# A change to a kernel

A Trainium2 kernel in raw Bass. Each change is traced through the code before it is run; then its result is given, and at the end why.

## The inputs

From the reference program:

~~~python
kernel_name = 'mk_decoder_postln_d1_seqx_r8_474e57'
~~~

The reference program's inputs, by name, type and shape:

~~~text
x: float32 [8, 128, 512]
ctx_4096: float32 [8, 128, 512]
L0_attn_Wq: float32 [512, 512]
L0_attn_Wk: float32 [512, 128]
L0_attn_Wv: float32 [512, 128]
L0_attn_Wo: float32 [512, 512]
L0_xattn_Wq: float32 [512, 4096]
L0_xattn_Wk: float32 [512, 512]
L0_xattn_Wv: float32 [512, 512]
L0_xattn_Wo: float32 [4096, 512]
L0_ffn_gate_w: float32 [8, 512]
L0_ffn_base_w: float32 [512, 512]
L0_ffn_base_b: float32 [512]
L0_ffn_lora_A: float32 [8, 16, 512]
L0_ffn_lora_B: float32 [8, 512, 16]
~~~

## The kernel

This version passes the check below. Parts that the changes do not touch are left out, as marked.

~~~python
from contextlib import ExitStack
import concourse.bass as bass
from concourse import mybir
F32 = mybir.dt.float32
F32R = mybir.dt.float32r
BF16 = mybir.dt.bfloat16
I32 = mybir.dt.int32
U32 = mybir.dt.uint32
ALU = mybir.AluOpType
ACT = mybir.ActivationFunctionType
AX_X = mybir.AxisListType.X
P = 128
B, T, D = 8, 128, 512
C = D // P
H, KV, HD = 32, 8, 16
GS = H // KV
HALF = HD // 2
KD = KV * HD
UN = 4
UH = H // UN
VW = HD + 2
# ... lines 22 to 26 left out
E, R, TOPK = 8, 16, 2
ER = E * R
# ... lines 29 to 31 left out
C_COS, C_SIN, C_NSIN, C_IOTA = 0, HD, HD + HALF, HD + 2 * HALF
C_N = C_IOTA + E
def post_ln_decoder(nc, x, context, sa_wq, sa_wk, sa_wv, sa_wo, xa_wq, xa_wk, xa_wv, xa_wo,
                    gate_w, base_w, base_b, lora_a, lora_b, table, mask, out):
    with ExitStack() as ctx:
        def sbuf(name, shape, dt=F32, scope=ctx):
            return scope.enter_context(nc.sbuf_tensor(name, shape, dt))
        def sem(name):
            return ctx.enter_context(nc.semaphore(name))
        bank = [ctx.enter_context(nc.psum_tensor(f"bank{i}", [P, 512], F32)) for i in range(6)]
        score_banks = ctx.enter_context(nc.psum_tensor("score_banks", [P, 2, 512], F32))
        y = sbuf("y", [P, B, D])
# ... lines 44 to 55 left out
        xwo_raw = sbuf("xwo_raw", [P, 2, D])
# ... lines 57 to 59 left out
        cx_raw = sbuf("cx_raw", [P, 2, D])
        vfm = sbuf("vfm", [P, 2, 4 * T])
        pa = ExitStack()
        wqh = sbuf("wqh", [P, C, D], F32R, pa)
        wql = sbuf("wql", [P, C, D], F32R, pa)
        wkvh = sbuf("wkvh", [P, C, 2 * KD], F32R, pa)
        wkvl = sbuf("wkvl", [P, C, 2 * KD], F32R, pa)
        wraw = sbuf("wraw", [P, C * (2 * D + 2 * KD)], F32, pa)
        wq_raw = wraw[:, 0:C * D].rearrange("p (c n) -> p c n", c=C)
        wkv_raw = wraw[:, C * D:C * (D + 2 * KD)].rearrange("p (c n) -> p c n", c=C)
        wo_raw = wraw[:, C * (D + 2 * KD):].rearrange("p (c n) -> p c n", c=C)
        xin = sbuf("xin", [P, D], F32, pa)
        xth = sbuf("xth", [P, C, T], F32R, pa)
        xtl = sbuf("xtl", [P, C, T], F32R, pa)
        rot1 = sbuf("rot1", [P, H + KV, HD], F32, pa)
        rot2 = sbuf("rot2", [P, H + KV, HD], F32, pa)
        roped = sbuf("roped", [P, H + KV, HD], F32, pa)
        qs = sbuf("qs", [P, H, 2, 2, HD], F32R, pa)
        ks = sbuf("ks", [P, KV, 4, 2, HD], F32R, pa)
        vnext = sbuf("vnext", [P, KV, HD], F32, pa)
        qt = sbuf("qt", [P, H // 2, T], F32R, pa)
        kt = sbuf("kt", [P, KV, T], F32R, pa)
        woh = sbuf("woh", [P, C, D], F32R, pa)
        wol = sbuf("wol", [P, C, D], F32R, pa)
        vaug = sbuf("vaug", [P, KV, VW], F32, pa)
        probs = sbuf("probs", [P, 2, UH, T], F32, pa)
# ... lines 86 to 92 stand in the diff
        xnorm = sbuf("xnorm", [P, D], F32, pa)
        pa.close()
        pb = ExitStack()
        cxh = sbuf("cxh", [P, C, B * T], F32R, pb)
        cxl = sbuf("cxl", [P, C, B * T], F32R, pb)
        kh = sbuf("kh", [P, B, KEYS], F32R, pb)
# ... lines 99 to 103 left out
        xwoh = sbuf("xwoh", [P, 2, 2, D], F32R, pb)
        xwol = sbuf("xwol", [P, 2, 2, D], F32R, pb)
# ... lines 106 to 116 left out
        gate_raw = sbuf("gate_raw", [E, D], F32, pc)
        bias = sbuf("bias", [P, D], F32, pc)
        bwh = sbuf("bwh", [P, C, D], F32R, pc)
        bwl = sbuf("bwl", [P, C, D], F32R, pc)
        agh = sbuf("agh", [P, C, ER + E], F32R, pc)
        agl = sbuf("agl", [P, C, ER + E], F32R, pc)
        lbh = sbuf("lbh", [P, D], F32R, pc)
        lbl = sbuf("lbl", [P, D], F32R, pc)
        lwh = sbuf("lwh", [P, 2, P], F32R, pc)
        lwl = sbuf("lwl", [P, 2, P], F32R, pc)
        lowg = sbuf("lowg", [P, B, ER + E], F32, pc)
        wlow = sbuf("wlow", [P, B, ER], F32, pc)
# ... lines 129 to 132 left out
        gates = sbuf("gates", [P, TOPK, B, E], F32, pc)
# ... lines 134 to 136 left out
        la_raw, lb_raw = lora_raw[:, 0:D], lora_raw[:, D:2 * D]
        consts_in = sem("consts_in")
        ident_made = sem("ident_made")
        wq_in, wkv_in, wo_in = sem("wq_in"), sem("wkv_in"), sem("wo_in")
        w_hi, w_lo, wq_hi, wq_split = sem("w_hi"), sem("w_lo"), sem("wq_hi"), sem("wq_split")
        x_in, xres_in = sem("x_in"), sem("xres_in")
        xt_ready, xt_hi, xt_split = sem("xt_ready"), sem("xt_hi"), sem("xt_split")
        q_ready, kv_ready = sem("q_ready"), sem("kv_ready")
        roped_q, roped_k, q_hi, k_hi, q_lo, k_lo = (sem(n) for n in ("roped_q", "roped_k", "q_hi", "k_hi", "q_lo", "k_lo"))
        v_copied, v_set = sem("v_copied"), sem("v_set")
        stack_ready, stack_act, stack_dve = sem("stack_ready"), sem("stack_act"), sem("stack_dve")
        scores_ready, max_ready, exp_done = sem("scores_ready"), sem("max_ready"), sem("exp_done")
        pt_ready, pt_copied = sem("pt_ready"), sem("pt_copied")
        pv_ready, attn_set = sem("pv_ready"), sem("attn_set")
        at_ready, at_hi, at_split = sem("at_ready"), sem("at_hi"), sem("at_split")
        proj_ready, y_added, normed, y_set = sem("proj_ready"), sem("y_added"), sem("normed"), sem("y_set")
        x1_ready, x1_hi, x1_split = sem("x1_ready"), sem("x1_hi"), sem("x1_split")
        dve_chain = sem("dve_chain")
        xwq_in, xwo_in, xwkv_in = sem("xwq_in"), sem("xwo_in"), sem("xwkv_in")
        xw_hi, xwq_split, xwo_split, xwkv_split = sem("xw_hi"), sem("xwq_split"), sem("xwo_split"), sem("xwkv_split")
        cx_in = (sem("cx_in0"), sem("cx_in1"))
        cx_ready, cx_hi, cx_split = sem("cx_ready"), sem("cx_hi"), sem("cx_split")
        k_done, v_done, xk_hi, xk_split = sem("k_done"), sem("v_done"), sem("xk_hi"), sem("xk_split")
        vfm_copied, vt_ready, xv_hi, xv_split = sem("vfm_copied"), sem("vt_ready"), sem("xv_hi"), sem("xv_split")
        xq_done, xq_hi, xq_split = sem("xq_done"), sem("xq_hi"), sem("xq_split")
        xs_done, xmax_ready, xexp_done, xp_normed = sem("xs_done"), sem("xmax_ready"), sem("xexp_done"), sem("xp_normed")
        xpt_ready, xpt_hi, xpt_split = sem("xpt_ready"), sem("xpt_hi"), sem("xpt_split")
# ... lines 164 to 170 stand in the diff
        lw_ready, lw_hi, lw_split = sem("lw_ready"), sem("lw_hi"), sem("lw_split")
        ff_ready, ff_added, out_set = sem("ff_ready"), sem("ff_added"), sem("out_set")
        stored = sem("stored")
        block = ctx.enter_context(nc.Block())
        TM, QB, KVB, CT, TP = bank[0], bank[1], bank[2], bank[3], (bank[4], bank[5])
        SC = score_banks
        XQ, XT, XO, XY = (bank[1], bank[2]), bank[0], bank[3], (bank[4], bank[5])
        FX, FG, FY = (XQ[1], XQ[0]), (XT, XO), (SC[:, 0, :], SC[:, 1, :], bank[4][:], bank[5][:])
# ... lines 179 to 182 left out
        NF = C + 3
        HB = B // 2
        LATE = 2 * NQ - AHEAD
        KV_STEPS = {LATE: (("k", 0),), LATE + 1: (("v", 0),), LATE + 2: (("k", 1), ("t", 0)), LATE + 3: (("v", 1),),
                    LATE + 4: (("t", 1), ("k", 2))}
        KV_BANK = {("k", 0): XQ[0], ("k", 1): XQ[0], ("k", 2): XQ[0], ("k", 3): XQ[0],
                   ("v", 0): XQ[1], ("v", 1): XQ[0], ("v", 2): XQ[1], ("v", 3): XQ[1],
                   ("t", 0): XQ[1], ("t", 1): XQ[1], ("t", 2): XT, ("t", 3): XT}
        FW_STEPS = {LATE: (0,), LATE + 1: (1,), LATE + 2: (2, 3), LATE + 3: (4, 5), LATE + 4: (6,)}
# ... lines 192 to 195 left out
        STACK = (QB, KVB, TM)
# ... lines 197 to 199 left out
        def chunked(ap):
            return ap[:, :].rearrange("p (c n) -> p c n", c=C)
# ... lines 202 to 204 left out
        def _(sp):
# ... lines 206 to 242 left out
            for c in range(C):
                sp.dma_start(lb_raw[:, c * ER:(c + 1) * ER].rearrange("p (e r) -> p e r", e=E),
# ... lines 245 to 247 left out
            sp.dma_start(bias[:], base_b.rearrange("(o n) -> o n", o=1).to_broadcast([P, D])).then_inc(bias_in, 16)
# ... lines 249 to 253 left out
            for b in range(B):
                sp.wait_ge(out_set, b + 1)
# ... lines 256 to 258 left out
        def _(pool):
# ... lines 260 to 265 left out
            pool.memset(vaug[:, :, HD:HD + 1], 1.0).then_inc(ident_made, 1)
            pool.wait_ge(ident_made, 5)
            pool.tensor_copy(identb[:], ident[:]).then_inc(ident_made, 1)
            def low_parts(b):
                pool.wait_ge(q_hi, b + 1)
                pool.tensor_tensor(qs[:, :, 1, :, :], roped[:, 0:H, :].unsqueeze(2).to_broadcast([P, H, 2, HD]),
                                   qs[:, :, 0, :, :].bitcast(F32), ALU.subtract).then_inc(q_lo, 1)
                pool.wait_ge(k_hi, b + 1)
                pool.tensor_tensor(ks[:, :, :, 1, :], roped[:, H:, :].unsqueeze(2).to_broadcast([P, KV, 4, HD]),
                                   ks[:, :, :, 0, :].bitcast(F32), ALU.subtract).then_inc(k_lo, 1)
            def set_v(b):
                if b >= 1:
                    pool.wait_ge(pv_ready, UN * b)
                pool.wait_ge(v_copied, b + 1)
                pool.tensor_copy(vaug[:, :, 0:HD], vnext[:]).then_inc(v_set, 1)
# ... lines 281 to 283 left out
            def split(raw, hi, lo, done):
                pool.tensor_tensor(hi, raw, one[:].unsqueeze(2).to_broadcast(raw.shape), ALU.mult).then_inc(xw_hi, 1)
                hi_count[0] += 1
                pool.wait_ge(xw_hi, hi_base[0] + hi_count[0])
                pool.tensor_tensor(lo, raw, hi.bitcast(F32), ALU.subtract).then_inc(done, 1)
# ... lines 289 to 321 left out
                    keep_norm(b - 1)
            pool.wait_ge(scores_ready, UN * B)
            split_pair(0, 0, between=lambda: keep_norm(B - 1))
            split_pair(0, 1)
            loop(pool, 0, XG - 1, pool_group)
# ... lines 327 to 332 stand in the diff
                pool.tensor_tensor(y[:, b, :], y[:, b, :], bias[:], ALU.add).then_inc(x2_kept, 1)
        @block.tensor
        def _(pe):
            def three_passes(o, pairs, n):
                last = None
# ... lines 338 to 342 left out
            def transpose4(dst, srcs):
                for j, s in enumerate(srcs):
                    last = pe.transpose(dst[:, j * P:(j + 1) * P], s, ident[:])
                return last
# ... lines 347 to 384 left out
            def scores(n):
                b, k = n // UN, n % UN
# ... lines 387 to 393 left out
                for odd in range(2):
                    pe.matmul(SC[:, odd, :], identb[:], maskb[:].unsqueeze(1).to_broadcast([P, 4, T]),
                              start=True, stop=False, skip_group_check=True)
                for i in range(UH // 2):
                    for odd in range(2):
                        h = UH * k + 2 * i + odd
                        rows = slice(64 * odd, 64 * odd + 64)
                        last = pe.matmul(SC[:, odd, i * T:(i + 1) * T], qt[rows, h // 2, :], kt[rows, h // GS, :],
# ... lines 402 to 409 left out
            def weigh_values(n):
                b, k = n // UN, n % UN
# ... lines 412 to 416 left out
                for s in range(UH):
                    h = UH * k + 2 * (s % 4) + s // 4
                    last = pe.matmul(CT[:, s * VW:(s + 1) * VW], pt[:, s, :], vaug[:, h // GS, :],
                                     start=True, stop=True)
                last.then_inc(pv_ready, 1)
            def attn_transpose(b):
                pe.wait_ge(attn_set, UN * (b + 1))
                if b == 0:
# ... lines 425 to 431 stand in the diff
                             C).then_inc(proj_ready, 1)
            def norm_transpose(b):
                pe.wait_ge(normed, b + 1)
                if b + 2 < B:
                    pe.wait_ge(stack_act, 3 * b + 9)
                transpose4(TM, [xnorm[:, c * P:(c + 1) * P] for c in range(C)]).then_inc(x1_ready, 1)
            def cx_transpose(b):
# ... lines 439 to 443 left out
                transpose4(XQ[b % 2], [cx_raw[:, b % 2, c * P:(c + 1) * P] for c in range(C)]).then_inc(cx_ready, 1)
# ... lines 445 to 459 left out
            def kv_step(g, kind, blk):
                n, q = g * NKV, g * NQ
                if (kind, blk) == ("k", 0):
                    pe.wait_ge(xwkv_split, g + 1)
                if (kind, blk) in (("k", 0), ("v", 0)):
                    j = "kv".index(kind)
                    if first(g):
                        pe.wait_ge(cx_split, B - 1 + j)
                    else:
                        pe.wait_ge(xq_split, q - 1 + j)
                elif kind == "k":
                    pe.wait_ge(*{1: (xk_split, n + 1), 2: (vfm_copied, n + 2), 3: (xq_split, q + 1)}[blk])
                elif kind == "v":
                    pe.wait_ge(*{1: (xk_split, n + 2), 2: (xv_split, n + 2), 3: (xq_split, q + 2)}[blk])
                else:
                    pe.wait_ge(vfm_copied, n + blk + 1)
                    if blk % 2 == 1:
                        pe.wait_ge(xv_split, n + blk)
                    if blk == 2 and first(g):
                        pe.wait_ge(x1_split, B)
                if kind == "t":
                    transpose4(KV_BANK[kind, blk], [vfm[:, blk % 2, t * T:(t + 1) * T] for t in range(4)])\
                        .then_inc(vt_ready, 1)
                elif kind == "k":
                    project_block(g, blk, 0, KV_BANK[kind, blk]).then_inc(k_done, 1)
                else:
                    project_block(g, blk, 1, KV_BANK[kind, blk]).then_inc(v_done, 1)
            def project_queries(g, part):
# ... lines 488 to 503 left out
                if quarter % 2 == 0:
                    run(XQ[j][:], ops[:n], last=False)
                else:
                    run(XQ[j][:], ops[n:], first=False).then_inc(xq_done, 1)
# ... lines 508 to 543 left out
                ops = []
                for j in range(2):
                    cols = slice(j * T, (j + 1) * T)
                    ops += passes(xoh[:, cols], xol[:, cols], xwoh[:, w, j, :], xwol[:, w, j, :])
                run(XY[u % 2][:], ops).then_inc(xy_ready, 1)
            def weights_transpose(i):
# ... lines 550 to 556 stand in the diff
                    pe.wait_ge(lora_in, 16 * (C + 1))
                if i < C:
                    srcs = [base_raw[oc // 2][:, (oc % 2) * D + i * P:(oc % 2) * D + (i + 1) * P] for oc in range(C)]
                elif i < C + 2:
                    srcs = [(lb_raw, la_raw)[i - C][:, c * P:(c + 1) * P] for c in range(C)]
                if i < C + 2:
                    transpose4(XQ[i % 2], srcs).then_inc(fw_ready, 1)
                    return
                pe.wait_ge(gate_in, 16)
                for c in range(C):
                    mm = pe.transpose(XQ[0][:, c * E:(c + 1) * E], gate_raw[:, c * P:(c + 1) * P], ident[0:E, 0:E])
                mm.then_inc(fw_ready, 1)
            def pe_units(g, last):
                for u in range(NU):
# ... lines 571 to 577 left out
                    elif u < LATE:
                        project_queries(g, u + AHEAD)
                    elif last:
                        for i in FW_STEPS[u]:
                            weights_transpose(i)
                    else:
                        for kind, blk in KV_STEPS[u]:
                            kv_step(g + 1, kind, blk)
# ... lines 586 to 588 left out
            def rest_of_projections(g):
                project_queries(g, 0)
                project_queries(g, 1)
                kv_step(g, "t", 2)
                project_queries(g, 2)
                project_queries(g, 3)
                kv_step(g, "k", 3)
                cross_scores(g, 0)
                kv_step(g, "v", 3)
                project_queries(g, 4)
                kv_step(g, "t", 3)
            def pe_group(g):
                pe_units(g, last=False)
                kv_step(g + 1, "v", 2)
# ... lines 603 to 611 left out
            x_transpose(1)
            stack_transpose(0, (5,))
            scores(0)
            project_q(1)
            for b in range(B):
# ... lines 617 to 637 stand in the diff
                    cx_transpose(3)
                if b == 1:
                    pe.wait_ge(w_lo, 2)
                if b >= 1:
                    project_out(b - 1)
# ... lines 643 to 661 left out
                if b + 1 == B:
                    kv_step(0, "k", 0)
                weigh_values(n + 3)
            norm_transpose(B - 2)
            kv_step(0, "v", 0)
            attn_transpose(B - 1)
            kv_step(0, "k", 1)
            project_out(B - 1)
            kv_step(0, "t", 0)
            kv_step(0, "v", 1)
            kv_step(0, "t", 1)
            norm_transpose(B - 1)
            kv_step(0, "k", 2)
            kv_step(0, "v", 2)
            rest_of_projections(0)
            loop(pe, 0, XG - 1, pe_group)
            pe_units(XG - 1, last=True)
            def x2_transpose(b):
                pe.wait_ge(x2_normed, b + 1)
# ... lines 681 to 687 stand in the diff
                ops = []
                for c in range(C):
                    ops += passes(x1h[:, c, toks], x1l[:, c, toks], wh[:, c, :], wl[:, c, :])
# ... lines 691 to 696 stand in the diff
            def base(b):
                if b >= 4:
                    pe.wait_ge(ff_added, b - 3)
                elif b >= 2:
                    pe.wait_ge(xy_added, XG * NU - 3 + b)
                run(FY[b % 4], tile_passes(b, bwh, bwl), last=False)
            def low_transpose(b):
                pe.wait_ge(wlow_set, b // HB + 1)
# ... lines 705 to 707 left out
            def lora(b):
                pe.wait_ge(lw_split, b + 1)
                run(FY[b % 4], passes(lwh[:, b % 2, :], lwl[:, b % 2, :], lbh[:], lbl[:]), first=False)\
# ... lines 711 to 719 left out
            rows_of(range(HB))
            for b in range(HB - 1):
                base(b)
            x2_transpose(HB)
            x2_transpose(HB + 1)
            base(HB - 1)
            rows_of(range(HB, B))
# ... lines 727 to 741 left out
            for b in range(HB, B):
# ... lines 743 to 746 left out
        def _(act):
            def copy(o, i):
                return act.activation(o, i, ACT.Copy)
            def split_weights(n, raw, hi, loaded, count):
                act.wait_ge(loaded, count)
                copy(hi[:], raw).then_inc(w_hi, 1)
            def x_high(b):
                act.wait_ge(xt_ready, b + 1)
                copy(xth[:], chunked(QB)).then_inc(xt_hi, 1)
            def stack_high(b):
                act.wait_ge(roped_q, b + 1)
                copy(qs[:, :, 0, :, :], roped[:, 0:H, :].unsqueeze(2).to_broadcast([P, H, 2, HD])).then_inc(q_hi, 1)
                act.wait_ge(roped_k, b + 1)
                copy(ks[:, :, :, 0, :], roped[:, H:, :].unsqueeze(2).to_broadcast([P, KV, 4, HD])).then_inc(k_hi, 1)
            def copy_v(b):
# ... lines 762 to 764 left out
                copy(vnext[:], KVB[:, KD:2 * KD].rearrange("p (g d) -> p g d", g=KV)).then_inc(v_copied, 1)
            def stack_copy(b, groups):
                for g in groups:
                    dst = {3: qt[:, 12:16, :], 4: kt[:, 0:4, :], 5: kt[:, 4:8, :]}[g]
                    act.wait_ge(stack_ready, 6 * b + g + 1)
                    copy(dst, chunked(STACK[g % 3])).then_inc(stack_act, 1)
            def exponentials(n):
                act.wait_ge(max_ready, n + 1)
                if n >= 2:
                    act.wait_ge(pt_ready, 2 * (n - 1))
                for s in range(UH):
                    last = act.activation(probs[:, n % 2, s, :], SC[:, s // 4, (s % 4) * T:(s % 4 + 1) * T], ACT.Exp,
                                          bias=nmax[:, n % 2, 1, s:s + 1], scale=HD ** -0.5)
                last.then_inc(exp_done, 1)
            def pt_copy(n):
                for g in range(2):
                    act.wait_ge(pt_ready, 2 * n + g + 1)
                    copy(pt[:, 4 * g:4 * g + 4, :], chunked(TP[g])).then_inc(pt_copied, 1)
            def attn_high(b):
                act.wait_ge(at_ready, b + 1)
                copy(ath[:], chunked(TM)).then_inc(at_hi, 1)
            def norm_high(b):
                act.wait_ge(x1_ready, b + 1)
                copy(x1h[:, :, b * T:(b + 1) * T], chunked(TM)).then_inc(x1_hi, 1)
            def cx_high(b):
                act.wait_ge(cx_ready, b + 1)
                copy(cxh[:, :, b * T:(b + 1) * T], chunked(XQ[b % 2])).then_inc(cx_hi, 1)
            def keys_high(g, blk):
                src, half = block_of(blk)
                act.wait_ge(k_done, g * NKV + blk + 1)
                copy(kh[:, 4 * half:4 * half + 4, src * T:(src + 1) * T], chunked(KV_BANK["k", blk])).then_inc(xk_hi, 1)
            def values_copy(g, blk):
# ... lines 797 to 799 left out
                copy(vfm[:, blk % 2, :], KV_BANK["v", blk][:]).then_inc(vfm_copied, 1)
            def values_high(g, blk):
                src, half = block_of(blk)
                act.wait_ge(vt_ready, g * NKV + blk + 1)
                copy(vh[:, 4 * half:4 * half + 4, src, :], chunked(KV_BANK["t", blk])).then_inc(xv_hi, 1)
            def kv_step(g, kind, blk):
                {"k": keys_high, "v": values_copy, "t": values_high}[kind](g, blk)
            def queries_high(g, h, j):
                act.wait_ge(xq_done, g * NQ + 2 * h + j + 1)
                copy(xqh[:, h % 2, j, :], XQ[j][:]).then_inc(xq_hi, 1)
            def cross_exp(g, u):
# ... lines 811 to 813 left out
                for j in range(2):
                    last = act.activation(xp[:, u % 2, j, :], SC[:, u % 2, j * KEYS:(j + 1) * KEYS], ACT.Exp,
                                          bias=xmax[:, u % 2, 1, j:j + 1], scale=XSCALE,
                                          accum_out=xsum[:, u % 2, 0, j:j + 1])
                last.then_inc(xexp_done, 1)
            def cross_pt_high(g, u):
                act.wait_ge(xpt_ready, g * NU + u + 1)
                copy(xpth[:], XT[:].rearrange("p (c n) -> p c n", c=2)).then_inc(xpt_hi, 1)
            def cross_o_high(g, u):
                act.wait_ge(xo_ready, g * NU + u + 1)
# ... lines 824 to 829 stand in the diff
                    copy(lbh[:], XQ[0][:]).then_inc(fw_hi, 1)
                elif i == C + 1:
                    copy(agh[:, :, 0:ER], chunked(XQ[1])).then_inc(fw_hi, 1)
                else:
                    copy(agh[:, :, ER:], XQ[0][:, 0:C * E].rearrange("p (c e) -> p c e", c=C)).then_inc(fw_hi, 1)
            def act_units(g, last):
                for u in range(NU):
# ... lines 837 to 839 left out
                    if u >= LATE:
                        if last:
                            for i in FW_STEPS[u]:
                                weights_high(i)
                        else:
                            for kind, blk in KV_STEPS[u]:
                                kv_step(g + 1, kind, blk)
                    elif (u + AHEAD) % 2 == 1:
                        queries_high(g, (u + AHEAD) // 4, (u + AHEAD) % 4 // 2)
                    cross_o_high(g, u)
            def rest_of_projections(g):
                kv_step(g, "v", 2)
                queries_high(g, 0, 0)
                kv_step(g, "t", 2)
                queries_high(g, 0, 1)
                kv_step(g, "k", 3)
                cross_exp(g, 0)
                kv_step(g, "v", 3)
                kv_step(g, "t", 3)
# ... lines 859 to 863 left out
            for c in range(C):
                copy(wqh[:, c, :], wq_raw[:, c, :]).then_inc(wq_hi, 1)
            split_weights(1, wkv_raw, wkvh, wkv_in, 32)
            act.wait_ge(consts_in, 32)
            copy(maskb[:], maskf[:]).then_inc(w_hi, 1)
            copy_v(0)
            stack_high(0)
            split_weights(2, wo_raw, woh, wo_in, 16)
            stack_copy(0, (3, 4))
            x_high(1)
            stack_copy(0, (5,))
            exponentials(0)
# ... lines 876 to 892 stand in the diff
                if b + 1 < B:
                    copy_v(b + 1)
                    stack_high(b + 1)
                else:
                    cx_high(4)
                    cx_high(5)
                pt_copy(n + 2)
                exponentials(n + 3)
                if b + 1 < B:
                    stack_copy(b + 1, (3, 4))
                else:
                    cx_high(6)
                    cx_high(7)
                pt_copy(n + 3)
                if b + 1 < B:
                    exponentials(n + 4)
# ... lines 909 to 911 left out
            kv_step(0, "k", 0)
            norm_high(B - 2)
            kv_step(0, "v", 0)
            attn_high(B - 1)
            kv_step(0, "k", 1)
            kv_step(0, "t", 0)
            kv_step(0, "v", 1)
            kv_step(0, "t", 1)
            norm_high(B - 1)
            kv_step(0, "k", 2)
# ... lines 922 to 924 left out
            def x2_high(b):
                act.wait_ge(x2_ready, b + 1)
                copy(x1h[:, :, b * T:(b + 1) * T], chunked(FX[b % 2])).then_inc(x2_hi, 1)
            def gates_of(half):
                act.wait_ge(top_ready, half + 1)
                s = slice(half * HB, (half + 1) * HB)
                act.activation(share[:, 1, s], share[:, 0, s], ACT.Exp).then_inc(top_exp, 1)
            for half in range(2):
                tiles = range(half * HB, (half + 1) * HB)
                x2_high(tiles[0])
                x2_high(tiles[1])
                for b in tiles:
                    act.wait_ge(ag_ready, b + 1)
                    copy(lowg[:, b, :], FG[b % 2][:, 0:ER + E]).then_inc(ag_copied, 1)
# ... lines 939 to 942 left out
            for b in range(B):
                if b == HB:
# ... lines 945 to 948 left out
                copy(lwh[:, b % 2, :], FX[b % 2][:, 0:P]).then_inc(lw_hi, 1)
        @block.vector
        def _(dve):
# ... lines 952 to 956 left out
            def low(o, whole, high):
                return dve.tensor_tensor(o, whole, high.bitcast(F32), ALU.subtract)
            def x_low(b):
                dve.wait_ge(xt_hi, b + 1)
                low(xtl[:], chunked(QB), xth[:]).then_inc(xt_split, 1)
            def rope(b, src, lo, hi, ready, done, others):
                heads = hi - lo
                v = src.rearrange("p (h d) -> p h d", h=heads)
                cos = consts[:, C_COS:C_COS + HD].unsqueeze(1).to_broadcast([P, heads, HD])
# ... lines 966 to 971 left out
                dve.tensor_tensor(rot1[:, lo:hi, :], v, cos, ALU.mult)
                dve.tensor_tensor(rot2[:, lo:hi, 0:HALF], v[:, :, HALF:], nsin, ALU.mult)
                link(dve.tensor_tensor(rot2[:, lo:hi, HALF:], v[:, :, 0:HALF], sin, ALU.mult))
                dve.tensor_tensor(roped[:, lo:hi, :], rot1[:, lo:hi, :], rot2[:, lo:hi, :], ALU.add).then_inc(done, 1)
# ... lines 976 to 980 left out
            def stack_copy(b):
                for g in range(3):
                    dve.wait_ge(stack_ready, 6 * b + g + 1)
                    dve.tensor_copy(qt[:, 4 * g:4 * g + 4, :], chunked(STACK[g])).then_inc(stack_dve, 1)
            def maxima(n):
                dve.wait_ge(scores_ready, n + 1)
                if n >= 2:
                    dve.wait_ge(exp_done, n - 1)
                link(dve.tensor_reduce(nmax[:, n % 2, 0, :].rearrange("p (o i) -> p o i", o=2),
                                       SC[:].rearrange("p o (i t) -> p o i t", i=4), AX_X, ALU.max))
                dve.tensor_scalar(nmax[:, n % 2, 1, :], nmax[:, n % 2, 0, :], -HD ** -0.5, None,
                                  ALU.mult).then_inc(max_ready, 1)
            def set_attn(n):
                k = n % UN
                dve.wait_ge(pv_ready, n + 1)
# ... lines 996 to 1002 stand in the diff
            def attn_low(b):
                dve.wait_ge(at_hi, b + 1)
                low(atl[:], chunked(TM), ath[:]).then_inc(at_split, 1)
            def add_residual(b):
                dve.wait_ge(proj_ready, b + 1)
                dve.tensor_tensor(xpre[:], TM[:], y[:, b, :], ALU.add).then_inc(y_added, 1)
# ... lines 1009 to 1032 left out
            def layer_norm(b):
# ... lines 1034 to 1037 left out
                dve.tensor_scalar(xnorm[:], xpre[:], meanvar[:, 0, 0:1], r, ALU.subtract, ALU.mult).then_inc(normed, 1)
            def norm_low(b):
                dve.wait_ge(x1_hi, b + 1)
                s = slice(b * T, (b + 1) * T)
                low(x1l[:, :, s], chunked(TM), x1h[:, :, s]).then_inc(x1_split, 1)
            def weights_low(n, raw, hi, lo):
                dve.wait_ge(w_hi, n)
                low(lo[:], raw, hi[:]).then_inc(w_lo, 1)
            def cx_low(b):
                dve.wait_ge(cx_hi, b + 1)
                s = slice(b * T, (b + 1) * T)
                low(cxl[:, :, s], chunked(XQ[b % 2]), cxh[:, :, s]).then_inc(cx_split, 1)
            def keys_low(g, blk):
# ... lines 1051 to 1053 left out
                low(kl[at], chunked(KV_BANK["k", blk]), kh[at]).then_inc(xk_split, 1)
            def values_low(g, blk):
# ... lines 1056 to 1058 left out
                low(vl[at], chunked(KV_BANK["t", blk]), vh[at]).then_inc(xv_split, 1)
            def kv_step(g, kind, blk):
                if kind != "v":
                    {"k": keys_low, "t": values_low}[kind](g, blk)
            def queries_low(g, h, j):
                dve.wait_ge(xq_hi, g * NQ + 2 * h + j + 1)
                low(xql[:, h % 2, j, :], XQ[j][:], xqh[:, h % 2, j, :]).then_inc(xq_split, 1)
# ... lines 1066 to 1080 left out
            def cross_pt_low(g, u):
                dve.wait_ge(xpt_hi, g * NU + u + 1)
                low(xptl[:], XT[:].rearrange("p (c n) -> p c n", c=2), xpth[:]).then_inc(xpt_split, 1)
            def cross_o_low(g, u):
                dve.wait_ge(xo_hi, g * NU + u + 1)
                low(xol[:], XO[:, 0:2 * T], xoh[:]).then_inc(xo_split, 1)
# ... lines 1087 to 1103 stand in the diff
            def moments(first, n):
                for b in range(first, first + n):
                    last = dve.bn_aggr(meanvar[:, b, :], stats[:, b, :])
                link(last)
            def scales(first, n):
                return rsqrt(n, meanvar[:, first:first + n, 1])
            def normalize(b, scale, done):
                dve.tensor_scalar(y[:, b, :], y[:, b, :], meanvar[:, b, 0:1], scale,
                                  ALU.subtract, ALU.mult).then_inc(done, 1)
            def dve_units(g, last):
                for u in range(NU):
                    if u + 1 < NU:
                        cross_max(g, u + 1)
                    cross_pt_low(g, u)
# ... lines 1118 to 1127 stand in the diff
                        queries_low(g, (u + AHEAD) // 4, (u + AHEAD) % 4 // 2)
                    if u >= 1:
                        cross_add(g, u - 1)
                    cross_o_low(g, u)
                    if last and u > NU - B:
                        done = u - 1 - (NU - B)
                        ins = tile_stats(done, xy_added, g * NU + u)
                        if done >= HB - 1:
                            link(ins)
                        if done == HB - 1:
                            moments(0, HB)
                        elif done == HB:
                            rsqrt_guess(HB, meanvar[:, 0:HB, 1])
                        elif done == HB + 1:
                            rsqrt_steps(HB, (2,))
                        elif done == HB + 2:
                            scale = rsqrt_steps(HB, (1, 0))
                            for b in range(HB):
                                normalize(b, scale[:, b:b + 1], x2_normed)
                cross_add(g, NU - 1)
            def rest_of_projections(g):
                queries_low(g, 0, 0)
                kv_step(g, "t", 2)
                queries_low(g, 0, 1)
                kv_step(g, "k", 3)
                cross_max(g, 0)
                cross_norm(g, 0)
                kv_step(g, "t", 3)
# ... lines 1156 to 1160 left out
            for c in range(C):
                dve.wait_ge(wq_hi, c + 1)
                low(wql[:, c, :], wq_raw[:, c, :], wqh[:, c, :]).then_inc(wq_split, 1)
# ... lines 1164 to 1169 left out
            low(qs[:, :, 1, :, :], roped[:, 0:H, :].unsqueeze(2).to_broadcast([P, H, 2, HD]), qs[:, :, 0, :, :])\
# ... lines 1171 to 1173 left out
            low(ks[:, :, :, 1, :], roped[:, H:, :].unsqueeze(2).to_broadcast([P, KV, 4, HD]), ks[:, :, :, 0, :])\
               .then_inc(k_lo, 1)
            stack_copy(0)
            x_low(1)
            maxima(0)
            dve.wait_ge(xres_in, 16)
            for b in range(B):
                n = UN * b
# ... lines 1182 to 1200 stand in the diff
                else:
                    cx_low(3)
                set_attn(n + 1)
                if b >= 1:
                    add_residual(b - 1)
                if b + 1 == B:
                    cx_low(4)
                    cx_low(5)
                maxima(n + 3)
                if b + 1 < B:
                    stack_copy(b + 1)
                else:
                    cx_low(6)
                set_attn(n + 2)
                if b + 1 == B:
                    cx_low(7)
                if b + 1 < B:
                    maxima(n + 4)
# ... lines 1219 to 1223 left out
                    layer_norm(b - 1)
            kv_step(0, "k", 0)
            set_attn(UN * B - 1)
            norm_low(B - 2)
            attn_low(B - 1)
# ... lines 1229 to 1236 stand in the diff
            dve.wait_ge(y_set, B)
            rest_of_projections(0)
            chain_base = chain[0]
            loop(dve, 0, XG - 1, dve_group)
            links[0], chain[0] = chain_base + (XG - 1) * 2 * NU, 0
            dve_units(XG - 1, last=True)
            def x2_low(b):
                dve.wait_ge(x2_hi, b + 1)
                s = slice(b * T, (b + 1) * T)
                low(x1l[:, :, s], chunked(FX[b % 2]), x1h[:, :, s]).then_inc(x2_split, 1)
            def expert_rows(half):
                t = slice(half * HB, (half + 1) * HB)
                dve.wait_ge(ag_copied, (half + 1) * HB)
                for b in range(B)[t]:
                    last = dve.max(top[:, b, :], lowg[:, b, ER:])
                link(last)
                dve.tensor_tensor(share[:, 0, t], top[:, t, 1], top[:, t, 0], ALU.subtract).then_inc(top_ready, 1)
                for b in range(B)[t]:
                    last = dve.max_index(topi[:, b, :], top[:, b, :], lowg[:, b, ER:])
# ... lines 1256 to 1261 left out
                iota = consts[:, C_IOTA:C_IOTA + E].unsqueeze(1).to_broadcast([P, HB, E])
                for i in range(TOPK):
                    last = dve.tensor_tensor(gates[:, i, t], iota, topf[:, t, i].unsqueeze(2).to_broadcast([P, HB, E]),
                                             ALU.is_equal)
                link(last)
                for i in range(TOPK):
                    last = dve.tensor_tensor(gates[:, i, t], gates[:, i, t],
                                             share[:, 2 + i, t].unsqueeze(2).to_broadcast([P, HB, E]), ALU.mult)
                link(last)
                link(dve.tensor_tensor(gates[:, 0, t], gates[:, 0, t], gates[:, 1, t], ALU.add))
                dve.tensor_tensor(wlow[:, t, :].rearrange("p b (e r) -> p b e r", e=E),
                                  lowg[:, t, 0:ER].rearrange("p b (e r) -> p b e r", e=E),
                                  gates[:, 0, t, :].unsqueeze(3).to_broadcast([P, HB, E, R]), ALU.mult)\
                   .then_inc(wlow_set, 1)
            def lw_low(b):
                dve.wait_ge(lw_hi, b + 1)
                low(lwl[:, b % 2, :], FX[b % 2][:, 0:P], lwh[:, b % 2, :]).then_inc(lw_split, 1)
# ... lines 1279 to 1282 left out
            def last_norm(first, n):
                scale = scales(first, n)
                for i in range(n):
                    normalize(first + i, scale[:, i:i + 1], out_set)
# ... lines 1287 to 1290 left out
            moments(HB, HB)
            x2_low(3)
            scale = scales(HB, HB)
            for b in range(HB, B):
                normalize(b, scale[:, b - HB:b - HB + 1], x2_normed)
            expert_rows(0)
            for b in range(HB, B):
                x2_low(b)
            lw_low(0)
            lw_low(1)
            add_residual_2(0)
            lw_low(2)
            add_residual_2(1)
            lw_low(3)
            expert_rows(1)
            add_residual_2(2)
            add_residual_2(3)
            for b in range(HB):
# ... lines 1309 to 1321 stand in the diff
            last_norm(HB, HB)
_NAMES = ["x", "ctx_4096", "L0_attn_Wq", "L0_attn_Wk", "L0_attn_Wv", "L0_attn_Wo", "L0_xattn_Wq", "L0_xattn_Wk",
          "L0_xattn_Wv", "L0_xattn_Wo", "L0_ffn_gate_w", "L0_ffn_base_w", "L0_ffn_base_b", "L0_ffn_lora_A",
          "L0_ffn_lora_B"]
def _tables(np):
    inv = (1.0 / np.float32(500000.0) ** (np.arange(0, HD, 2, dtype=np.float32) / np.float32(HD))).astype(np.float32)
    angle = np.arange(T, dtype=np.float32)[:, None] * inv[None, :]
    cos, sin = np.cos(angle), np.sin(angle)
    iota = np.broadcast_to(np.arange(E, dtype=np.float32), (T, E))
# ... lines 1331 to 1334 left out
def kernel(**inputs):
# ... lines 1336 to 1345 left out
    o = nc.dram_tensor("out_0", (B, T, D), F32, kind="ExternalOutput").ap()
# ... lines 1347 to 1349 left out
~~~

## The check

Each version is built for the chip and then run in the instruction-level simulator with its race detector on. The run must end, and the outputs must be finite and agree with the reference within bounds. A version can fail by a data race, a semaphore race, a deadlock, NaN or inf, wrong values, a read of memory that it has not written, or a refusal by the build. The simulator fills memory that was never written with NaN and refuses most reads of bytes that still belong to an earlier tile.

## Change 1, to the kernel above

~~~diff
--- before.py
+++ after.py
@@ -86,7 +86,7 @@
         pt = sbuf("pt", [P, UH, T], F32, pa)
         nmax = sbuf("nmax", [P, 2, 2, UH], F32, pa)
         rsum = sbuf("rsum", [P, UH], F32, pa)
-        attn = sbuf("attn", [P, D], F32, pa)
+        attn = sbuf("attn", [P, 2, D], F32, pa)
         ath = sbuf("ath", [P, C, T], F32R, pa)
         atl = sbuf("atl", [P, C, T], F32R, pa)
         xpre = sbuf("xpre", [P, D], F32, pa)
@@ -164,7 +164,7 @@
         xo_ready, xo_hi, xo_split = sem("xo_ready"), sem("xo_hi"), sem("xo_split")
         xy_ready, xy_added = sem("xy_ready"), sem("xy_added")
         base_in, lora_in, gate_in, bias_in = sem("base_in"), sem("lora_in"), sem("gate_in"), sem("bias_in")
-        fw_ready, fw_hi, fw_split = sem("fw_ready"), sem("fw_hi"), sem("fw_split")
+        fw_ready, fw_kept, fw_hi, fw_split = sem("fw_ready"), sem("fw_kept"), sem("fw_hi"), sem("fw_split")
         x2_normed, x2_ready, x2_hi, x2_split, x2_kept = (sem(n) for n in ("x2_normed", "x2_ready", "x2_hi", "x2_split", "x2_kept"))
         ag_ready, ag_copied = sem("ag_ready"), sem("ag_copied")
         top_ready, top_exp, wlow_set = sem("top_ready"), sem("top_exp"), sem("wlow_set")
@@ -327,6 +327,19 @@
             hi_base[0], hi_count[0] = 5 + (XG - 1) * 9, 0
             for p in (2, 3):
                 split_pair(XG - 1, p, (XG - 1, p - 2))
+            for i in range(NF):
+                whole = vfm[:, i % 2, :]
+                pool.wait_ge(fw_hi, i + 1)
+                pool.wait_ge(fw_kept, i + 1)
+                if i < C:
+                    o, w, hi = bwl[:, i, :], whole, bwh[:, i, :]
+                elif i == C:
+                    o, w, hi = lbl[:], whole, lbh[:]
+                elif i == C + 1:
+                    o, w, hi = agl[:, :, 0:ER], whole.rearrange("p (c n) -> p c n", c=C), agh[:, :, 0:ER]
+                else:
+                    o, w, hi = agl[:, :, ER:], whole[:, 0:C * E].rearrange("p (c e) -> p c e", c=C), agh[:, :, ER:]
+                pool.tensor_tensor(o, w, hi.bitcast(F32), ALU.subtract).then_inc(fw_split, 1)
             pool.wait_ge(bias_in, 16)
             for b in range(B):
                 pool.wait_ge(x2_ready, b + 1)
@@ -425,7 +438,7 @@
                     pe.wait_ge(stack_act, 6)
                 else:
                     pe.wait_ge(x1_split, b)
-                transpose4(TM, [attn[:, c * P:(c + 1) * P] for c in range(C)]).then_inc(at_ready, 1)
+                transpose4(TM, [attn[:, b % 2, c * P:(c + 1) * P] for c in range(C)]).then_inc(at_ready, 1)
             def project_out(b):
                 pe.wait_ge(at_split, b + 1)
                 three_passes(TM[:], [((ath[:, c, :], atl[:, c, :]), (woh[:, c, :], wol[:, c, :])) for c in range(C)],
@@ -550,7 +563,7 @@
                 if i < 2:
                     pe.wait_ge(xq_split, XG * NQ - 1 + i)
                 else:
-                    pe.wait_ge(fw_split, i - 1)
+                    pe.wait_ge(fw_hi, i - 1)
                 if i == 0:
                     pe.wait_ge(base_in, 32)
                 if i == C:
@@ -617,21 +630,21 @@
                 n = UN * b
                 scores(n + 1)
                 probs_transpose(n)
-                if b >= 2:
-                    norm_transpose(b - 2)
                 if b + 1 < B:
                     if b >= 1:
                         project_q(b + 1)
                 else:
                     cx_transpose(0)
                     cx_transpose(1)
-                if b >= 1:
-                    attn_transpose(b - 1)
+                if b >= 2:
+                    norm_transpose(b - 2)
                 if b + 1 == B:
                     cx_transpose(2)
                 weigh_values(n)
                 scores(n + 2)
                 probs_transpose(n + 1)
+                if b >= 1:
+                    attn_transpose(b - 1)
                 if b + 1 < B:
                     project_kv(b + 1)
                 else:
@@ -681,7 +694,7 @@
                 if b >= 2:
                     pe.wait_ge(x2_split, b - 1)
                 else:
-                    pe.wait_ge(fw_split, NF - 1 + b)
+                    pe.wait_ge(fw_hi, NF - 1 + b)
                 transpose4(FX[b % 2], [y[:, b, c * P:(c + 1) * P] for c in range(C)]).then_inc(x2_ready, 1)
             def tile_passes(b, wh, wl):
                 toks = slice(b * T, (b + 1) * T)
@@ -691,6 +704,8 @@
                 return ops
             def low_and_gate(b):
                 pe.wait_ge(x2_split, b + 1)
+                if b == 0:
+                    pe.wait_ge(fw_split, NF)
                 if b >= 2:
                     pe.wait_ge(ag_copied, b - 1)
                 run(FG[b % 2][:, 0:ER + E], tile_passes(b, agh, agl)).then_inc(ag_ready, 1)
@@ -824,6 +839,10 @@
                 copy(xoh[:], XO[:, 0:2 * T]).then_inc(xo_hi, 1)
             def weights_high(i):
                 act.wait_ge(fw_ready, i + 1)
+                if i >= 2:
+                    act.wait_ge(fw_split, i - 1)
+                wide = C * E if i == C + 2 else D
+                copy(vfm[:, i % 2, 0:wide], XQ[i % 2][:, 0:wide]).then_inc(fw_kept, 1)
                 if i < C:
                     copy(bwh[:, i, :], XQ[i % 2][:]).then_inc(fw_hi, 1)
                 elif i == C:
@@ -876,17 +895,18 @@
             for b in range(B):
                 n = UN * b
                 pt_copy(n)
+                if b + 1 == B:
+                    cx_high(0)
+                exponentials(n + 1)
+                if b + 1 == B:
+                    cx_high(1)
                 if b >= 2:
                     norm_high(b - 2)
                 if b + 1 == B:
-                    cx_high(0)
-                    cx_high(1)
-                exponentials(n + 1)
+                    cx_high(2)
+                pt_copy(n + 1)
                 if b >= 1:
                     attn_high(b - 1)
-                if b + 1 == B:
-                    cx_high(2)
-                pt_copy(n + 1)
                 if b + 1 == B:
                     cx_high(3)
                 exponentials(n + 2)
@@ -996,7 +1016,7 @@
                 pv = CT[:, 0:UH * VW].rearrange("p (s v) -> p s v", s=UH)
                 link(dve.reciprocal(rsum[:], pv[:, :, HD]))
                 for odd in range(2):
-                    o = attn[:, k * UH * HD:(k + 1) * UH * HD].rearrange("p (i o d) -> p o i d", o=2, d=HD)[:, odd]
+                    o = attn[:, n // UN % 2, k * UH * HD:(k + 1) * UH * HD].rearrange("p (i o d) -> p o i d", o=2, d=HD)[:, odd]
                     last = dve.tensor_tensor(o, pv[:, 4 * odd:4 * odd + 4, 0:HD],
                                              rsum[:, 4 * odd:4 * odd + 4].unsqueeze(2).to_broadcast([P, 4, HD]), ALU.mult)
                 last.then_inc(attn_set, 1)
@@ -1087,17 +1107,6 @@
             def cross_add(g, u):
                 dve.wait_ge(xy_ready, g * NU + u + 1)
                 dve.tensor_tensor(y[:, u % B, :], XY[u % 2][:], y[:, u % B, :], ALU.add).then_inc(xy_added, 1)
-            def weights_low_part(i):
-                dve.wait_ge(fw_hi, i + 1)
-                if i < C:
-                    low(bwl[:, i, :], XQ[i % 2][:], bwh[:, i, :]).then_inc(fw_split, 1)
-                elif i == C:
-                    low(lbl[:], XQ[0][:], lbh[:]).then_inc(fw_split, 1)
-                elif i == C + 1:
-                    low(agl[:, :, 0:ER], chunked(XQ[1]), agh[:, :, 0:ER]).then_inc(fw_split, 1)
-                else:
-                    low(agl[:, :, ER:], XQ[0][:, 0:C * E].rearrange("p (c e) -> p c e", c=C),
-                        agh[:, :, ER:]).then_inc(fw_split, 1)
             def tile_stats(b, added, count):
                 dve.wait_ge(added, count)
                 return dve.bn_stats(stats[:, b, :], y[:, b, :])
@@ -1118,10 +1127,7 @@
                     if u + 1 < NU:
                         cross_norm(g, u + 1)
                     if u >= LATE:
-                        if last:
-                            for i in FW_STEPS[u]:
-                                weights_low_part(i)
-                        else:
+                        if not last:
                             for kind, blk in KV_STEPS[u]:
                                 kv_step(g + 1, kind, blk)
                     elif (u + AHEAD) % 2 == 1:
@@ -1182,19 +1188,19 @@
                 if b >= 1:
                     set_attn(n - 1)
                 maxima(n + 1)
+                if b + 1 == B:
+                    cx_low(0)
+                    cx_low(1)
                 if b >= 2:
                     norm_low(b - 2)
                 if b + 1 == B:
-                    cx_low(0)
-                    cx_low(1)
+                    cx_low(2)
                 if b == 0:
                     weights_low(3, wo_raw, woh, wol)
                 set_attn(n)
+                maxima(n + 2)
                 if b >= 1:
                     attn_low(b - 1)
-                if b + 1 == B:
-                    cx_low(2)
-                maxima(n + 2)
                 if b + 1 < B:
                     rope_q(b + 1)
                     rope_k(b + 1)
@@ -1229,8 +1235,8 @@
             kv_step(0, "k", 1)
             add_residual(B - 1)
             tile_moments(B - 1)
+            kv_step(0, "t", 0)
             layer_norm(B - 1)
-            kv_step(0, "t", 0)
             kv_step(0, "t", 1)
             norm_low(B - 1)
             kv_step(0, "k", 2)
@@ -1309,13 +1315,17 @@
                 last = tile_stats(b, ff_added, b + 1)
             link(last)
             moments(0, HB)
-            lw_low(4)
-            lw_low(5)
-            last_norm(0, HB)
+            scale = scales(0, HB)
+            lw_low(HB)
+            lw_low(HB + 1)
+            normalize(0, scale[:, 0:1], out_set)
+            normalize(1, scale[:, 1:2], out_set)
             for b in range(HB, B):
                 add_residual_2(b)
                 if b + 2 < B:
                     lw_low(b + 2)
+                    i = b - HB + 2
+                    normalize(i, scale[:, i:i + 1], out_set)
                 last = tile_stats(b, ff_added, b + 1)
             link(last)
             moments(HB, HB)
~~~

### Trace

1. The hunks in order.
- `attn` becomes `[P, 2, D]`, 2 KiB more per partition in scope `pa`.
- New semaphore `fw_kept`.
- Pool gains a loop over `NF` = 7 pieces: reads `vfm[:, i % 2]` and `bwh`/`lbh`/`agh`, writes the low parts, increments `fw_split`.
- `attn_transpose` reads `attn[:, b % 2]`.
- `weights_transpose` and `x2_transpose` wait on `fw_hi` in place of `fw_split`.
- The decoder loop on PE moves `norm_transpose` and `attn_transpose` later.
- `low_and_gate(0)` waits `fw_split` at `NF`.
- ACT `weights_high` copies the bank to `vfm` first.
- ACT and DVE decoder loops are reordered to match; `set_attn` uses the parity.
- DVE loses `weights_low_part`; `kv_step(0, "t", 0)` precedes `layer_norm(B - 1)`; the tail interleaves `normalize`.

2. `attn` slots. `set_attn(n)` writes slot `n // 4 % 2`. In iteration b=1, PE issues `weigh_values(4)`, later `attn_transpose(0)` reading slot 0 after `attn_set` >= 4. DVE `set_attn(4)` may run before that transpose, but it writes slot 1. Slot 0 is next written by `set_attn(8)`, which waits `pv_ready` 9, raised by PE in iteration 2, after `attn_transpose(0)`. The Trainium skill states (TensorE page) that matmuls complete in program order, so the read is over. After the loop: `attn_transpose(7)` reads slot 1 after `attn_set` 32. With one slot this order would race; two close it.

3. Bank TM. In iteration b, `norm_transpose(b-2)` writes TM, then ACT `norm_high`, DVE `norm_low`, then `attn_transpose(b-1)` waits `x1_split` >= b-1, which is the `norm_low(b-2)` increment. For b=1 it waits `stack_act` 6, both batches' ACT copies. `project_out(b-1)` waits `at_split`. TM stays ordered.

4. Banks QB and KVB at b=7. `cx_transpose(0)` and `(1)` now precede `norm_transpose(5)`, whose wait was `stack_act` >= 3*5+9 = 24. Did that wait protect groups 3 and 4 of batch 7? Their own waits are left out. Group 4 fills `kt[:, 0:4]`, which `scores(28)` reads for heads 0 to 7; group 3 is copied by ACT before group 4. `scores(28)` and `scores(29)` run on PE before these transposes, and must have waited for `kt`. So groups 3 and 4 have left their banks; group 5 is in TM. In middle trips `project_q(b+1)` writes QB only after the x tile transposed there is split. No printed line shows a conflict.

5. Deadlock in the decoder loop, middle trip b=3, n=12. PE: scores 13, probs 12, `project_q(4)`, norm 1, weigh 12, scores 14, probs 13, attn 2, `project_kv`, out 2. ACT: pt 12, exp 13, norm_high 1, pt 13, attn_high 2, exp 14. DVE: set 11, max 13, norm_low 1, set 12, max 14, attn_low 2.
- exp 13 needs max 13, which needs scores 13: earlier.
- norm_high 1 needs PE norm 1, which needs `normed` 2 from the end of DVE iteration 2.
- scores 14 needs exp 13; pt 13 needs probs 13; attn_high 2 needs attn 2, which needs set 11 and norm_low 1.
- max 14 needs scores 14, issued before attn 2; exp 14 needs max 14.
No cycle.

6. The b=7 trip. ACT: pt 28, cx_high 0, exp 29, cx_high 1, norm_high 5, cx_high 2, pt 29, attn_high 6, cx_high 3. PE: cx 0, cx 1, norm 5, cx 2, weigh 28, scores 30, probs 29, attn 6, cx 3. `cx_transpose(2)` reuses XQ[0] after `cx_low(0)`, which DVE does before `norm_low(5)`. `cx_transpose(3)` needs `cx_low(1)`, also early. Each engine's order agrees.
After the loop, DVE `t 0` needs ACT `t 0`, after PE `t 0`, which follows `project_out(7)` and needs only `vfm_copied` 1. PE `norm_transpose(7)` comes later, after `t 1`, and waits `normed` 8. DVE runs `layer_norm(7)` before its own `t 1`. PE `t 1` needs `xv_split` 1 from `t 0`. No cycle.

7. Staging of weights. ACT piece i: wait `fw_ready` i+1, for i>=2 wait `fw_split` i-1, copy XQ[i % 2] to `vfm[:, i % 2]`, then the high copy raises `fw_hi`. Pool waits `fw_hi` and `fw_kept` at i+1.
- i=0: is an old reader of `vfm` alive? PE `t 3` of the last group was issued before `pe_units`, so `fw_ready` 1 follows its completion.
- i=2: ACT waits `fw_split` 1, Pool's read of slot 0. i=6 waits 5, piece 4, slot 0. Correct.
- PE piece i waits `fw_hi` i-1: piece i-2's high copy. The kept copy precedes it on ACT, strict FIFO by the Trainium skill (PSUM page), and PE no longer depends on a DVE read of the bank, since that read is gone.
- Piece 6 uses width 32 in both places; the columns read are those written.

8. Operands on Pool. `vfm`, `bwh`, `agh` are SBUF; no PSUM operand reaches Pool, which the Trainium skill forbids. F32 minus an F32 bitcast into F32R is the form of the existing `split`. Shapes: piece 5 is [P, 4, 128] on all three since ER = 128; piece 6 is [P, 4, 8].

9. Can Pool be late for ever? Its loop follows `split_pair(XG - 1, 3, ...)`, whose waits are left out; its query weights feed queries of the last group, projected at units before `LATE`, ahead of the weight pieces, and its output weights feed `cross_out` from unit 25 on. Pool then waits only for ACT pieces; ACT piece i waits only for Pool piece i-2. No cycle. `x2_kept` simply follows.

10. Readers of the low parts. `agl` is read by `low_and_gate`, whose first call waits `fw_split` 7. `bwl` and `lbl` are read in `base` and `lora`, issued after `rows_of(range(HB))`, whose body is left out but holds that call by its place. `x2_transpose(0)` writes XQ[1], last held piece 5: `fw_hi` 6 = `NF - 1`. `x2_transpose(1)` writes XQ[0], piece 6: `fw_hi` 7. Both right.

11. Memory aliases. `bwl` reuses older scopes' bytes, now written by Pool. Its wait passes through `fw_hi`, `fw_ready` and PE order, as late as the old DVE write did. The tiles after `attn` in `pa` shift by 2 KiB; what `pb` holds at those offsets is partly left out, so this remains a small risk. Overall space cannot be totalled.

12. Tail. `scales(0, 4)` yields columns 0 to 3. `normalize` runs for 0 and 1, then b=4 gives i=2 and b=5 gives i=3, so `out_set` rises in tile order 0 to 7. `last_norm(HB, HB)` overwrites the scale after all four uses, with `link(last)` in between. `add_residual_2` touches other rows of `y`. `lw_low(4)` now waits behind `scales`, which needs nothing from PE.

13. Forecast. The riskiest new access is ACT's rewrite of `vfm[:, i % 2]` against Pool's read, closed by `act.wait_ge(fw_split, i - 1)`; the next is `attn`, closed by the second slot. The residue is unseen layout under the shifted `pa` tiles and the unseen waits of `cx_transpose`. A pass is expected.

Verdict before the run: it passes the check (chance of passing: 80 in 100).

### Result

The version passed the check.

## Why change 1 passed

A near version failed with a data race:

~~~text
RaceCondition: Single-core race (core 0)
WRITE(attn) without proper synchronization with prior op READ(attn) which is PE instruction #279, but this WRITE is only synchronized with PE instructions through #260.
Prior Instruction I-842 :  PE Matmult wait:S[stack_act]>=6 out=[dt.float32@bank0_set:[[512, 128], [1, 128]]] in=[dt.float32@ident_set:[[128, 128], [1, 128]], dt.float32@attn_set:[[512, 128], [1, 128]]] start_tensor_calc=True stop_tensor_calc=True is_transpose=True tile_size=(128, 128) tile_position=(0, 0) 
[cut]
~~~

From that version to this one:

~~~diff
--- before.py
+++ after.py
@@ -87,5 +87,5 @@
         nmax = sbuf("nmax", [P, 2, 2, UH], F32, pa)
         rsum = sbuf("rsum", [P, UH], F32, pa)
-        attn = sbuf("attn", [P, D], F32, pa)
+        attn = sbuf("attn", [P, 2, D], F32, pa)
         ath = sbuf("ath", [P, C, T], F32R, pa)
         atl = sbuf("atl", [P, C, T], F32R, pa)
@@ -439,5 +439,5 @@
                 else:
                     pe.wait_ge(x1_split, b)
-                transpose4(TM, [attn[:, c * P:(c + 1) * P] for c in range(C)]).then_inc(at_ready, 1)
+                transpose4(TM, [attn[:, b % 2, c * P:(c + 1) * P] for c in range(C)]).then_inc(at_ready, 1)
             def project_out(b):
                 pe.wait_ge(at_split, b + 1)
@@ -1017,5 +1017,5 @@
                 link(dve.reciprocal(rsum[:], pv[:, :, HD]))
                 for odd in range(2):
-                    o = attn[:, k * UH * HD:(k + 1) * UH * HD].rearrange("p (i o d) -> p o i d", o=2, d=HD)[:, odd]
+                    o = attn[:, n // UN % 2, k * UH * HD:(k + 1) * UH * HD].rearrange("p (i o d) -> p o i d", o=2, d=HD)[:, odd]
                     last = dve.tensor_tensor(o, pv[:, 4 * odd:4 * odd + 4, 0:HD],
                                              rsum[:, 4 * odd:4 * odd + 4].unsqueeze(2).to_broadcast([P, 4, HD]), ALU.mult)
~~~

The easiest place to break was `attn`. The change issues `attn_transpose(b - 1)` after `weigh_values(n)`, while DVE's `set_attn(n)` waits only for `pv_ready` n + 1, raised by that `weigh_values(n)`. With one buffer, `set_attn(4)` could overwrite batch 0 while PE still had to transpose it.

The near version shows this. Its message names a WRITE of `attn` against PE #279, ordered only through #260; the reader waits `S[stack_act]>=6`, so it belongs to `attn_transpose(0)`. The writer is not named; it is likely `set_attn(4)`.

Here `attn = sbuf("attn", [P, 2, D], F32, pa)` gives two slots. Writer and reader pick theirs by `n // UN % 2` and `b % 2`. `set_attn(4)` writes slot 1. Slot 0 is next written by `set_attn(8)`, which waits `pv_ready` 9 from `weigh_values(8)`, issued in iteration 2 after `attn_transpose(0)`. The Trainium skill states that matmuls start and complete in program order, so that wait covers the read.

Before the change one buffer sufficed, because `attn_transpose(b - 1)` was issued before `weigh_values(n)`. The rule that a write needs a synchronized order after an earlier read comes from the message.

On a chip. No chip run of this version is shown, and a pass in the simulator leaves that open.

The trace in hindsight. Step 2 decided it: it found the single-slot race and closed it with `pv_ready` 9. One step has a false phrase: step 9, "ACT piece i waits only for Pool piece i-2". `weights_high` also waits `fw_ready` i + 1 from PE, as step 7 says, and pieces 0 and 1 wait for no Pool piece. There is still no cycle, since PE's piece i waits `fw_hi` i - 1, from piece i - 2.

Steps 4, 5 (that scores 14 needs exp 13), 6 (the waits of `cx_transpose`), 7 (the last group's `t 3`), 9, 10 and 11 lean in part on left-out lines. The pass settles their doubts for the simulator run: QB and KVB at b = 7, `rows_of`, and the shifted `pa` layout.

To carry over. When a compute reader is issued later on its queue than the instruction whose semaphore frees its buffer, recheck which increment the next writer waits for; a second slot is enough when the slot's next writer waits for that read, or for a compute instruction issued after it on the reader's in-order queue.
